# A change to a kernel

A Trainium2 kernel in raw Bass. Each change is traced through the code before it is run; then its result is given, and at the end why.

## The inputs

From the reference program:

~~~python
kernel_name = 'mk_decoder_preln_d1_seqx_r8_6f096d'
~~~

The reference program's inputs, by name, type and shape:

~~~text
x: float32 [4, 256, 256]
ctx_1024: float32 [4, 256, 128]
L0_attn_attn_norm_w: float32 [256]
L0_attn_ffn_norm_w: float32 [256]
L0_attn_qkv_w: float32 [768, 256]
L0_attn_o_w: float32 [256, 256]
L0_attn_ffn_up_w: float32 [1024, 256]
L0_attn_ffn_down_w: float32 [256, 512]
L0_xattn_Wq: float32 [128, 128]
L0_xattn_bq: float32 [128]
L0_xattn_Wk: float32 [128, 128]
L0_xattn_bk: float32 [128]
L0_ffn_w_gate: float32 [1024, 256]
L0_ffn_w_up: float32 [1024, 256]
L0_ffn_w_down: float32 [256, 1024]
~~~

## The kernel

This version passes the check below. Parts that the changes do not touch are left out, as marked.

~~~python
from contextlib import ExitStack
import numpy as np
import concourse.bass as bass
from concourse import mybir
F32 = mybir.dt.float32
BF16 = mybir.dt.bfloat16
I16 = mybir.dt.int16
ALU = mybir.AluOpType
ACT = mybir.ActivationFunctionType
AX = mybir.AxisListType
P = 128
B, S, H = 4, 256, 256
CTX = 128
TOK = B * S
TILES = TOK // P
# ... lines 16 to 21 stand in the diff
FC = FF // P
EPS = 1e-5
QMIN = 1e-5
QMAX = 127.0
ROUND = 1.5 * 2.0**23
WORD = 0x4000
ROUND_WORD = ROUND + WORD
MASKED = -1e30
TERNARY = [("qkv", HC, 3 * H), ("o", HC, H), ("down", IC, H), ("gate", HC, FF), ("up", HC, FF), ("down2", FC, H)]
STAGE_SLOTS = 2
STAGE_COLS = 2048
R = 2
VR = 3
STAGES = {
# ... lines 36 to 41 left out
    "project_qkv": ("pe", 0.65, ["z_turned"], []),
    "rope": ("dve", 1.33, ["project_qkv"], [("rope_add", R)]),
    "v_out": ("act", 0.35, ["project_qkv"], [("v_write", R)]),
    "rope_add": ("pool", 1.38, ["rope"], [("turn_qk", R)]),
    "v_write": ("sp", 0.8, ["v_out"], []),
# ... lines 47 to 60 stand in the diff
    "turn_c": ("pe", 0.1, ["quant_c"], []),
    "c_turned": ("act", 0.25, ["turn_c"], [("project_o", R)]),
    "project_o": ("pe", 0.22, ["c_turned"], []),
    "add_o": ("dve", 0.39, ["project_o", "scale_c", "centre1"], []),
    "square": ("act", 0.38, ["add_o"], []),
    "rstd2": ("pool", 1.5, ["square"], []),
    "turn_h": ("pe", 0.22, ["add_o"], []),
# ... lines 68 to 120 left out
    "store": ("sp", 0.7, ["add_out"], []),
}
FIRST_NEEDS = {"project_qkv": [("qkv_clip", 0), ("qkv_clip", 1)],
               "scale_c": [("weight_scale", 1)], "scale_a": [("weight_scale", 2)],
               "scale_f": [("weight_scale", 4)], "scale_q": [("weight_scale", 5)],
               "project_o": [("weight_out", 0)], "ffn_down": [("weight_out", 1)],
               "gate_0": [("weight_out", 3)], "ffn_down2": [("weight_out", 4)], "ffn_gate": [("fold", 0)],
               "weigh1": [("loaded", "first")], "turn_z": [("loaded", "first")], "rope": [("loaded", "rope")],
               "scores": [("loaded", "mask"), ("mask_k", 0)], "spread_v": [("clear", 0)], "rotate": [("loaded", "had")],
               "half_paired": [("weight_out", 4)]}
WARM_UP = 14
# ... lines 132 to 138 stand in the diff
               "turn_u_0": ["u_copied"], "turn_u_1": ["u_paired"],
               "hadamard_0": ["half_copied"], "hadamard_1": ["half_paired"], "ffn_down2": ["add_out"],
               "weight_sum": ["weight_scale"], "context_qk": ["context_bias", "context_bias"],
               "energy": ["energy_sum"]}
LAST_EMPTIES = {readers[k]: (name, k) for name, readers in EMPTIED_BY.items() for k in range(len(readers))
                if readers[k] not in ("context", "gated", "add_down", "weight_scale", "context_bias",
                                      "energy_sum")}
GROUPS = [(0, 1), (1, 4), (4, TILES)]
def group_of(t):
    return next(i for i, (first, after_last) in enumerate(GROUPS) if t < after_last)
TILE_LAG = 5.25
WEIGHT_RANK = [33.5, 59, -1, 32, -2.5, 161.5]
CONTEXT_RANK = -8
URGENT = {"stats1": 78, "weigh1": 24.5, "centre1": -214, "quant_z": -6, "turn_z": -71.5, "z_turned": -39,
          "project_qkv": 161, "rope": -2.5, "rope_add": 2, "v_write": 5.5, "spread_v": 199, "qk_turned": -19,
          "mask_k": 7.5, "scores": 123, "shift": 9.5, "exp": -18, "turn_p": 124.5, "p_turned": 106.5,
          "apply_p": -27, "context": -76.5, "quant_c": 26.5, "turn_c": -214, "c_turned": 2,
          "project_o": 40.5, "add_o": 6, "square": -11, "rstd2": -39.5, "turn_h": -5, "h_turned": -22,
# ... lines 157 to 167 left out
TABLE_LOAD = 1.3
TABLE_RANK = 620.0
def table_of(name):
    return "exp" if name in ("exp", "energy_exp") else "silu" if name.startswith("silu") else None
# ... lines 172 to 178 stand in the diff
    for k, (name, (engine, cost, needs, readers)) in enumerate(STAGES.items()):
        if name in EMPTIED_BY:
            last = set(EMPTIED_BY[name])
            readers = readers + [x for s in last.union(*(STAGES[l][2] for l in last)) - {name}
                                 if name in STAGES[s][2] or s in last for x in STAGES[s][3]]
        for t in range(TILES) if name != "mask_k" else (0,):
# ... lines 185 to 187 left out
    for t in range(TILES):
        i = group_of(t)
        nodes["stats1", t][2].append(("loaded", f"tokens{i}"))
        nodes["centre1", t][2].append(("rstd1", i))
        nodes["quant_z", t][2].append(("scale1", i))
        nodes["rope", t][2].append(("scale_z", i))
        nodes["v_out", t][2].append(("scale_z", i))
        nodes["mix", t][2].extend(("att_turned", 2 * (t // 2) + i) for i in range(2))
    for i, (first, after_last) in enumerate(GROUPS):
        n, rank = after_last - first, TILE_LAG * first
        nodes["norm1", i] = ("pool", 0.6 + 0.15 * n, [("stats1", t) for t in range(first, after_last)],
                             rank + URGENT.get("norm1", 0))
        nodes["rstd1", i] = ("pool", 1.1 + 0.2 * n, [("norm1", i)], rank + URGENT.get("rstd1", 0))
        nodes["scale1", i] = ("dve", 0.75, [("norm1", i)] + [("weigh1", t) for t in range(first, after_last)],
                              rank + URGENT.get("scale1", 0))
        nodes["scale_z", i] = ("pool", 0.26, [("scale1", i), ("weight_scale", 0)],
                               rank + URGENT.get("scale_z", 0))
    nodes["spread_k", 0] = ("sp", 0.01, [("qk_turned", 0)], nodes["spread_k", 0][3])
# ... lines 206 to 212 stand in the diff
    for c in range(HC):
        nodes["qkv_round", c] = ("dve", 0.45, [("weight_scale", 0)], WEIGHT_RANK[0])
        nodes["qkv_out", c] = ("act", 0.70, [("qkv_round", c)], WEIGHT_RANK[0])
        nodes["qkv_clip", c] = ("dve", 0.30, [("qkv_out", c)], WEIGHT_RANK[0])
    for i, (_, c, m) in enumerate(TERNARY):
        rank, n = WEIGHT_RANK[i], c * m / 1000
        if i < STAGE_SLOTS:
            free = [("loaded", f"weight{2 * i}")]
        else:
            j = i - STAGE_SLOTS
            free = [("weight_load", j)]
            nodes["weight_load", j] = ("sp", 0.7, [("weight_out", j - 1)] if j else [("qkv_out", 1)], rank)
        nodes["weight_abs", i] = ("act", 0.22 + (0.83 * n if i else 0.65), free, rank)
# ... lines 226 to 244 stand in the diff
    nodes = graph()
    order = {e: [] for e in ("pe", "act", "dve", "pool", "sp")}
    held = [(None, 0)] * BANKS
    taken = {}
    free_at = dict.fromkeys(order, 0.0) | FREE_AT
    end = {("loaded", what): time for what, time in LOADED.items()}
# ... lines 251 to 253 left out
    while any(waiting.values()):
        for e in order:
# ... lines 256 to 258 left out
            for node in waiting[e].items():
                _, _, after, rank = nodes[node]
# ... lines 261 to 263 left out
                if node[0] in EMPTIED_BY:
                    empty = [p for p in held if not p[0] or end.get(p[0], 1e9) <= now]
                    if len(empty) < len(EMPTIED_BY[node[0]]):
                        continue
                if table_of(node[0]) not in (None, table):
                    rank += TABLE_RANK
                if best is None or (rank, node) < best:
                    best = (rank, node)
            if best:
# ... lines 273 to 282 left out
                for n, reader in enumerate(EMPTIED_BY.get(node[0], [])):
                    p = min((i for i in range(len(held)) if not held[i][0] or end.get(held[i][0], 1e9) <= now),
                            key=lambda i: (end[held[i][0]] if held[i][0] else 0.0, i))
# ... lines 286 to 289 left out
ORDER, TAKEN, PLANNED = plan()
def build(nc, x_in, qkv_w, o_w, down_w, gate_w, upper_w, down2_w, first_in, context_in, rope_in, mask_in, up_in,
          had_in, v_scratch, x_out):
    with ExitStack() as stack:
        def sb(name, shape, dt=F32):
# ... lines 295 to 308 stand in the diff
        had, had256 = had_tables[:, 0:P], had_tables[:, P:].rearrange("p (c m) -> p c m", c=HC)
        ones = sb("ones", [P, P])
        staging = sb("staging", [P, STAGE_SLOTS, STAGE_COLS])
        ternary = [sb(f"w_{n}", [P, c * m], BF16) for n, c, m in TERNARY]
# ... lines 313 to 318 left out
        att = sb("att", [P, 2, S])
        attT = sb("attT", [P, B, HC, S])
# ... lines 321 to 324 left out
        zT = sb("zT", [P, TILES, HC, P], BF16)
        rc = sb("rc", [P, R, 2 * H])
        rs = sb("rs", [P, R, 2 * H])
        rot = sb("rot", [P, R, 2 * H])
# ... lines 329 to 335 stand in the diff
        cT = sb("cT", [P, R, HC, P], BF16)
        junk = sb("junk", [P, H], BF16)
        junk4 = sb("junk4", [P, H], BF16)
        hT = sb("hT", [P, R, HC, P])
        ga = sb("ga", [P, R, INTER])
        aT = sb("aT", [P, R, IC, P], BF16)
        xT = sb("xT", [P, R, HC, P])
        x4T = sb("x4T", [P, R, HC, P])
        fq = sb("fq", [P, R, H])
        fT = sb("fT", [P, R, HC, P], BF16)
# ... lines 346 to 354 left out
        heads = sb("heads", [P, R, 2, NH])
        banks = stack.enter_context(nc.psum_tensor("banks", [P, BANKS, 512], F32))
# ... lines 357 to 364 left out
        dve_step, act_step, pool_step = sem("dve_step"), sem("act_step"), sem("pool_step")
        names = [n for n in STAGES if STAGES[n][0] != "sp" and n not in LAST_EMPTIES]
        names += ["norm1", "rstd1", "scale1", "scale_z", "turn_att"]
        done = {n: sem("done_" + n) for n in names}
# ... lines 369 to 374 left out
        v_spread = [sem(f"v_spread{i}") for i in range(VR)]
        k_spread = [sem(f"k_spread{i}") for i in range(R)]
        stored = sem("stored")
        qkv_part = TERNARY[0][2]
# ... lines 379 to 387 stand in the diff
        def ended(stage, t):
            if stage not in LAST_EMPTIES:
                return done[stage], t + 1
            name, k = LAST_EMPTIES[stage]
# ... lines 392 to 395 left out
        def _(sp):
            def load(dst, src, s):
                sp.dma_start(dst, src).then_inc(s, 16)
            def load_weight(i, src):
                _, c, m = TERNARY[i]
                if i == STAGE_SLOTS:
                    sp.wait_ge(qkv_integer, HC)
                elif i > STAGE_SLOTS:
                    sp.wait_ge(weight_integer, i - STAGE_SLOTS)
                load(staging[:, i % STAGE_SLOTS, 0:c * m].rearrange("p (c m) -> p c m", c=c),
                     src.rearrange("(c p) m -> p c m", p=P), weight_loaded[i])
            def load_tokens(first, last):
                load(xs[:, first:last, :], x_in[first * P:last * P, :].rearrange("(t p) m -> p t m", p=P),
                     x_loaded[GROUPS.index((first, last))])
            load_tokens(*GROUPS[0])
            load(first[:, :], first_in, first_loaded)
            load_tokens(*GROUPS[1])
            load(rope_tables[:, :], rope_in, rope_loaded)
# ... lines 414 to 416 left out
            load(mask[:, :], mask_in, mask_loaded)
            load(up_tables[:, :], up_in, up_loaded)
            load(had_tables[:, :], had_in, had_loaded)
            def v_write(t):
                sp.wait_ge(*ended("v_out", t))
                if t == 0:
                    sp.wait_ge(vs_set, 1)
                sp.dma_start(v_scratch[t * P:(t + 1) * P, :],
                             vs[:, t % R].rearrange("p h g d -> p (h g d)")).then_inc(v_written[t % R], 16)
            def spread_v(t):
                sp.wait_ge(v_written[t % R], 16 * (t // R + 1))
                if t < VR:
                    sp.wait_ge(cleared[(0, 1, 3)[t]], 1)
                if t >= VR:
                    sp.wait_ge(done["apply_p"], t - VR + 1)
                w = NH // 4 * (HD + 1)
                for h4 in range(4):
                    sp.dma_start(vd[BT * h4:BT * (h4 + 1), t % VR, :, h4, :],
                                 v_scratch[t * P:(t + 1) * P, w * h4:w * (h4 + 1)].rearrange(
                                     "(j k) m -> k j m", j=JB)).then_inc(v_spread[t % VR], 16)
            def spread_k(t):
                if t == 0:
                    return
                sp.wait_ge(*ended("qk_turned", t))
                if t == 1:
# ... lines 442 to 450 stand in the diff
            sources = [qkv_w, o_w, down_w, gate_w, upper_w, down2_w]
            run = {"v_write": v_write, "spread_v": spread_v, "spread_k": spread_k, "store": store,
                   "weight_load": lambda i: load_weight(i + STAGE_SLOTS, sources[i + STAGE_SLOTS])}
            for name, t in ORDER["sp"]:
                run[name](t)
            sp.wait_ge(stored, 16 * TILES)
        @block.gpsimd
        def _(pool):
            steps = [0]
            def step(ins):
                steps[0] += 1
                ins.then_inc(pool_step, 1)
                pool.wait_ge(pool_step, steps[0])
            g = nc.gpsimd
            g.memset(ones[:, :], 1.0).then_inc(consts_set, 1)
            g.memset(vs[:, :, :, :, HD:HD + 1], 1.0).then_inc(vs_set, 1)
            g.memset(sc[:, :, 40:41], -0.5).then_inc(consts_set, 1)
            pool.wait_ge(consts_set, 2)
            def clear(i):
                out = kd[:, 1] if i == 2 else vd[:, (0, 1, None, 2)[i]]
                g.memset(out, 0.0).then_inc(cleared[i], 1)
            def norm1(i):
                first, after_last = GROUPS[i]
                pool.wait_ge(done["stats1"], after_last)
                half, both, tmp = (sc[:, first:after_last, k] for k in (40, 3, 42))
                step(g.tensor_scalar(tmp, mv[:, first:after_last, 0, 1], 1.0 + EPS, EPS * EPS, ALU.mult, ALU.add))
                g.tensor_tensor(both, tmp, half, ALU.pow).then_inc(done["norm1"], 1)
            def rstd1(i):
                first, after_last = GROUPS[i]
                half, rstd, shift, tmp = (sc[:, first:after_last, k] for k in (40, 0, 12, 43))
# ... lines 481 to 483 left out
                g.tensor_scalar(shift, shift, -1.0, 1.0, ALU.mult, ALU.mult).then_inc(done["rstd1"], 1)
            def scale_z(i):
                first, after_last = GROUPS[i]
# ... lines 487 to 489 left out
                g.tensor_scalar(sc[:, first:after_last, 6], sc[:, first:after_last, 20], wscale[:, 0:1], 1.0 / QMAX,
                                ALU.mult, ALU.mult).then_inc(done["scale_z"], 1)
            def weight_round(i):
# ... lines 493 to 498 left out
            def energy_norm(i):
                free, before = free_of("energy", i)
                pool.wait_ge(free, before + 1)
                g.tensor_scalar(att[:, i % 2, :], att[:, i % 2, :], attm[:, 2, i:i + 1], -1.0 / S,
                                ALU.mult, ALU.add).then_inc(attention_ready, 1)
            def fold(_):
                pool.wait_ge(up_loaded, 16)
                for c in range(HC):
                    last = g.tensor_scalar(upw[:, c, :], upw[:, c, :], norm2w[:, c:c + 1], 1.0, ALU.mult, ALU.mult)
                    last.then_inc(up_ready, 1)
# ... lines 509 to 520 left out
            def dequant(t, at, out, w, stage, unit=1.0):
# ... lines 522 to 524 left out
                return g.tensor_scalar(sc[:, t, out:out + 1], sc[:, t, at:at + 1], wscale[:, w:w + 1], unit,
                                       ALU.mult, ALU.mult)
            def scale_c(t):
                dequant(t, 22, 7, 1, "context").then_inc(done["scale_c"], 1)
# ... lines 529 to 535 left out
            def butterfly(t):
# ... lines 537 to 540 left out
                pairs = ha[:, t % R, :].rearrange("p (g two w) -> p two g w", two=2, w=P)
                out = hb[:, t % R, :].rearrange("p (g two w) -> p two g w", two=2, w=P)
                g.tensor_tensor(out[:, 0], pairs[:, 0], pairs[:, 1], ALU.add).then_inc(done["butterfly"], 1)
                g.tensor_tensor(out[:, 1], pairs[:, 0], pairs[:, 1], ALU.subtract).then_inc(done["butterfly"], 1)
            def rope_add(t):
# ... lines 546 to 554 stand in the diff
                pool.wait_ge(done["square"], t + 1)
                step(g.tensor_scalar(sc[:, t, 41:42], sc[:, t, 5:6], 1.0 / H, EPS, ALU.mult, ALU.add))
                g.tensor_tensor(sc[:, t, 4:5], sc[:, t, 41:42], sc[:, t, 40:41], ALU.pow)
                g.tensor_tensor(xs[:, t, :], xs[:, t, :], xhat[:, t, :], ALU.add).then_inc(done["rstd2"], 1)
            def rstd3(t):
                pool.wait_ge(done["add_down"], t + 1)
                step(g.tensor_scalar(sc[:, t, 41:42], mv[:, t, 1, 1:2], EPS, 1.0, ALU.add, ALU.mult))
                g.tensor_tensor(sc[:, t, 1:2], sc[:, t, 41:42], sc[:, t, 40:41], ALU.pow).then_inc(done["rstd3"], 1)
            def rstd4(t):
                pool.wait_ge(done["square4"], t + 1)
                step(g.tensor_scalar(sc[:, t, 41:42], sc[:, t, 14:15], 1.0 / H, EPS, ALU.mult, ALU.add))
                g.tensor_tensor(sc[:, t, 2:3], sc[:, t, 41:42], sc[:, t, 40:41], ALU.pow).then_inc(done["rstd4"], 1)
            run = {"weight_round": weight_round, "scale_z": scale_z, "scale_c": scale_c,
                   "scale_a": scale_a, "scale_f": scale_f, "scale_q": scale_q, "fold": fold, "energy_norm": energy_norm, "quant_z": quant_z,
# ... lines 569 to 574 left out
        def _(act):
            steps = [0]
            def step(ins):
                steps[0] += 1
                ins.then_inc(act_step, 1)
                act.wait_ge(act_step, steps[0])
# ... lines 581 to 600 left out
            def context_bias(i):
                act.wait_ge(context_product, i + 1)
                for k in range(2):
                    a.activation(qkx[:, i, k * 512:(k + 1) * 512], place("context_qk", i, k), ACT.Identity,
                                 bias=bqk[:, i:i + 1]).then_inc(free_of("context_qk", i, k)[0], 1)
            def energy_exp(i):
                act.wait_ge(energy_largest, i + 1)
                if i >= 2:
                    act.wait_ge(done["turn_att"], i - 1)
# ... lines 610 to 627 left out
            def v_out(t):
                act.wait_ge(done["project_qkv"], t + 1)
# ... lines 630 to 632 left out
                a.activation(vs[:, t % R, :, :, 0:HD],
                             place("project_qkv", t, 1)[:, 0:H].rearrange("p (h g d) -> p h g d", h=4, d=HD), ACT.Copy,
                             scale=sc[:, t, 6:7]).then_inc(free_of("project_qkv", t, 1)[0], 1)
            def qk_turned(t):
                if t > R:
                    act.wait_ge(k_spread[t % R], k_count(t - R))
                turned("qk", t, qkT[:, t % R], "scores")
            def exp(t):
                act.wait_ge(*ended("shift", t))
                p = pr[:, t % R]
                a.activation(p, p, ACT.Exp, scale=HD ** -0.5).then_inc(done["exp"], 1)
            def p_turned(t):
# ... lines 645 to 647 left out
            def square(t):
                act.wait_ge(*ended("add_o", t))
# ... lines 650 to 671 left out
            def quant_c(t):
                quantise(t, 22, ctx[:, t % R, :], "context").then_inc(done["quant_c"], 1)
# ... lines 674 to 692 left out
            def silu2(t, n):
# ... lines 694 to 697 left out
                a.activation(gu[:, t % R, 512 * n:512 * (n + 1)], place(f"gate_{n}", t), ACT.Silu,
                             scale=sc[:, t, 10:11]).then_inc(free_of(f"gate_{n}", t)[0], 1)
            def copied(made, t, out, before):
# ... lines 701 to 703 left out
                a.copy(out, place(made, t)).then_inc(free_of(made, t)[0], 1)
# ... lines 705 to 710 left out
            run = {"weight_abs": weight_abs, "weight_out": weight_out, "qkv_out": qkv_out,
                   "context_bias": context_bias, "energy_exp": energy_exp,
                   "att_turned": att_turned, "z_turned": z_turned, "v_out": v_out, "qk_turned": qk_turned,
                   "exp": exp, "p_turned": p_turned, "c_turned": c_turned, "square": square, "square4": square4,
# ... lines 715 to 718 left out
                   "u_copied": u_copied, "half_copied": half_copied, "q_turned_0": lambda t: q_turned(t, 0),
                   "q_turned_1": lambda t: q_turned(t, 1)}
            for name, t in ORDER["act"]:
                run[name](t)
        @block.tensor
        def _(pe):
            m = nc.tensor.matmul
            def claim(name, t, k=0):
                free, before = free_of(name, t, k)
                if before:
                    pe.wait_ge(free, before)
                return place(name, t, k)
            def turn_tile(name, t, src, chunks, after):
                pe.wait_ge(*ended(after, t))
                out = claim(name, t)
                for c in range(chunks):
                    last = nc.tensor.transpose(out[:, c * P:(c + 1) * P], src[:, c * P:(c + 1) * P], ident)
                last.then_inc(done[name], 1)
            def turn_integers(name, t, src, chunks, after):
                pe.wait_ge(*ended(after, t))
                out = claim(name, t).bitcast(BF16)
                words = src.bitcast(BF16).rearrange("p (m two) -> p two m", two=2)[:, 0]
                for c in range(chunks):
                    last = nc.tensor.transpose(out[:, c * P:(c + 1) * P], words[:, c * P:(c + 1) * P], identb)
                last.then_inc(done[name], 1)
            def product(out, left, right, chunks):
                for c in range(chunks):
                    last = m(out, left[:, c, :], right[:, c, :], start=(c == 0), stop=(c == chunks - 1))
                return last
            def weight_sum(i):
                pe.wait_ge(weight_added, i + 1)
                out = claim("weight_sum", i)
# ... lines 751 to 754 left out
            def context_qk(i):
                pe.wait_ge(context_loaded, 16)
                for n in range(2):
                    last = m(claim("context_qk", i, n), wqkT[:, i * CTX:(i + 1) * CTX],
                             ctxT[:, n * 512:(n + 1) * 512], start=True, stop=True)
                last.then_inc(context_product, 1)
            def energy(i):
                b = i // 2
                if i == 0:
                    for j, k in ((0, 0), (0, 1), (1, 0), (1, 1)):
                        free, before = free_of("context_qk", j, k)
                        pe.wait_ge(free, before + 1)
                out = claim("energy", i)
                m(out[:, 0:S], qkx[:, 0, i * P:(i + 1) * P], qkx[:, 1, b * S:(b + 1) * S],
                  start=True, stop=True).then_inc(energy_ready, 1)
            def turn_att(i):
                pe.wait_ge(attention_ready, i + 1)
                out = claim("turn_att", i)
                for c in range(HC):
                    last = nc.tensor.transpose(out[:, c * P:(c + 1) * P], att[:, i % 2, c * P:(c + 1) * P], ident)
                last.then_inc(done["turn_att"], 1)
            def turn_z(t):
                if t == 0:
                    pe.wait_ge(first_loaded, 16)
                turn_integers("turn_z", t, z[:, t, :], HC, "quant_z")
            def project_qkv(t):
                pe.wait_ge(*ended("z_turned", t))
                if t == 0:
                    pe.wait_ge(qkv_ready, HC)
                left = zT[:, t]
                product(claim("project_qkv", t, 0), left, w_qkv[:, :, 0:2 * H], HC)
                product(claim("project_qkv", t, 1)[:, 0:H], left, w_qkv[:, :, 2 * H:3 * H],
                        HC).then_inc(done["project_qkv"], 1)
            def turn_qk(t):
                turn_tile("turn_qk", t, rot[:, t % R, :], 4, "rope_add")
# ... lines 790 to 806 stand in the diff
            def apply_p(t):
                pe.wait_ge(*ended("p_turned", t))
                pe.wait_ge(v_spread[t % VR], 64 * (t // VR + 1))
# ... lines 810 to 818 stand in the diff
                turn_integers("turn_c", t, ctx[:, t % R, :], HC, "quant_c")
            def project_o(t):
                pe.wait_ge(*ended("c_turned", t))
                if t == 0:
                    pe.wait_ge(weight_integer, 1)
                product(claim("project_o", t)[:, 0:H], cT[:, t % R], w_o, HC).then_inc(done["project_o"], 1)
            def turn_h(t):
                turn_tile("turn_h", t, xhat[:, t, :], HC, "add_o")
            def ffn_up(name, t, n):
                pe.wait_ge(*ended("h_turned", t))
                if t == 0:
                    pe.wait_ge(up_ready, HC)
                product(claim(name, t), hT[:, t % R], upw[:, :, n * INTER:(n + 1) * INTER], HC).then_inc(done[name], 1)
            def turn_a(t):
                turn_integers("turn_a", t, ga[:, t % R, :], IC, "quant_a")
            def ffn_down(t):
# ... lines 835 to 837 left out
                product(claim("ffn_down", t)[:, 0:H], aT[:, t % R], w_down, IC).then_inc(done["ffn_down"], 1)
            def turn_xln(t):
                turn_tile("turn_xln", t, xs[:, t, :], HC, "add_down")
            def mix(t):
                b = t // HC
# ... lines 843 to 845 left out
                product(claim("mix", t)[:, 0:H], xT[:, t % R], attT[:, b], HC).then_inc(done["mix"], 1)
            def turn_x3(t):
                turn_tile("turn_x3", t, xs[:, t, :], HC, "add_mix")
            def rotate(t):
# ... lines 850 to 852 left out
                product(claim("rotate", t)[:, 0:H], x4T[:, t % R], had256, HC).then_inc(done["rotate"], 1)
            def turn_f(t):
                turn_integers("turn_f", t, fq[:, t % R, :], HC, "quant_f")
            def gate_up(name, t, weights, n):
# ... lines 857 to 859 left out
                product(claim(name, t), fT[:, t % R], weights[:, :, 512 * n:512 * (n + 1)],
                        HC).then_inc(done[name], 1)
            def turn_u(t, n):
                turn_tile(f"turn_u_{n}", t, gu[:, t % R, 512 * n:512 * (n + 1)], 4, f"gated2_{n}")
            def hadamard(t, n):
                pe.wait_ge(*ended("u_paired", t))
                out = claim(f"hadamard_{n}", t)
                for c, chunk in enumerate((2 * n, 2 * n + 1, 2 * n + 4, 2 * n + 5)):
                    last = m(out[:, c * P:(c + 1) * P], uT[:, t % R, chunk, :], had, start=True, stop=True)
                last.then_inc(done[f"hadamard_{n}"], 1)
            def turn_q(t, n):
                turn_integers(f"turn_q_{n}", t, hb[:, t % R, 512 * n:512 * (n + 1)], 4, f"quant_q_{n}")
            def ffn_down2(t):
# ... lines 873 to 877 left out
                for c in range(FC):
                    by_bits = 4 * (c // 2 % 2) + 2 * (c // 4) + c % 2
                    last = m(out, qT[:, t % R, c, :], w_down2[:, by_bits, :], start=(c == 0), stop=(c == FC - 1))
                last.then_inc(done["ffn_down2"], 1)
# ... lines 882 to 900 left out
        def _(dve):
            steps = [0]
            v = nc.vector
            def step(ins):
                steps[0] += 1
                ins.then_inc(dve_step, 1)
                dve.wait_ge(dve_step, steps[0])
            def empties(name, t, ins, k=0):
                ins.then_inc(free_of(name, t, k)[0], 1)
# ... lines 910 to 913 left out
            def weight_scale(i):
# ... lines 915 to 924 left out
            def qkv_round(c):
                raw = qkv_chunk(staging[:, 0], c)
                v.tensor_scalar(raw, raw, winv[:, 0:1], ROUND, ALU.mult, ALU.add).then_inc(qkv_rounded, 1)
# ... lines 928 to 933 left out
                v.tensor_reduce(attm[:, 0, i:i + 1], place("energy", i)[:, 0:S], AX.X, ALU.max,
                                negate=True).then_inc(energy_largest, 1)
            def energy_sum(i):
                dve.wait_ge(energy_powers, i + 1)
                read("energy", i, v.reciprocal(attm[:, 2, i:i + 1], attm[:, 1, i:i + 1]))
            def quant_scale(t, at, src):
                s = sc[:, t, :]
                step(v.tensor_reduce(s[:, at:at + 1], src, AX.X, ALU.max, apply_absolute_value=True))
                step(v.tensor_scalar(s[:, at:at + 1], s[:, at:at + 1], QMIN, 1.0 / QMAX, ALU.max, ALU.mult))
                return v.reciprocal(s[:, at + 1:at + 2], s[:, at:at + 1])
            def factored_quant_scale(t, at, src, norm, factor):
                s = sc[:, t, :]
                step(v.tensor_reduce(s[:, at:at + 1], src, AX.X, ALU.max, apply_absolute_value=True))
                step(v.tensor_scalar(s[:, at:at + 1], s[:, at:at + 1], s[:, norm:norm + 1], QMIN, ALU.mult, ALU.max))
                step(v.reciprocal(s[:, at + 1:at + 2], s[:, at:at + 1]))
                return v.tensor_scalar(s[:, at + 1:at + 2], s[:, at + 1:at + 2], s[:, factor:factor + 1], QMAX,
                                       ALU.mult, ALU.mult)
            def stats(t, n):
                step(v.bn_stats(bn[:, t, n, :], xs[:, t, :]))
# ... lines 953 to 956 left out
            def weigh1(t):
# ... lines 958 to 960 left out
                step(v.scalar_tensor_tensor(z[:, t, :], xs[:, t, :], mv[:, t, 0, 0:1], norm1w, ALU.subtract, ALU.mult))
                v.tensor_reduce(sc[:, t, 20:21], z[:, t, :], AX.X, ALU.max,
                                apply_absolute_value=True).then_inc(done["weigh1"], 1)
            def scale1(i):
                first, after_last = GROUPS[i]
                dve.wait_ge(done["norm1"], i + 1)
                dve.wait_ge(done["weigh1"], after_last)
                both, largest, inverse = (sc[:, first:after_last, k] for k in (3, 20, 21))
                step(v.tensor_tensor(largest, largest, both, ALU.mult))
                step(v.tensor_scalar(largest, largest, QMIN, None, ALU.max))
# ... lines 971 to 977 stand in the diff
                    dve.wait_ge(rope_loaded, 16)
# ... lines 979 to 1003 stand in the diff
                    dve.wait_ge(done["turn_c"], t - R + 1)
                c = ctx[:, t % R, :]
                sums = place("apply_p", t)[:, 0:NH * (HD + 1)].rearrange("p (h d) -> p h d", d=HD + 1)
                step(v.reciprocal(heads[:, t % R, 1, :].unsqueeze(2), sums[:, :, HD:HD + 1]))
                read("apply_p", t, v.tensor_tensor(
                    c.rearrange("p (h d) -> p h d", d=HD), sums[:, :, 0:HD],
                    heads[:, t % R, 1, :].unsqueeze(2).broadcast_to([P, NH, HD]), ALU.mult))
                quant_scale(t, 22, c).then_inc(done["context"], 1)
            def add_o(t):
                dve.wait_ge(done["project_o"], t + 1)
                dve.wait_ge(done["scale_c"], t + 1)
                empties("project_o", t, v.scalar_tensor_tensor(
                    xhat[:, t, :], place("project_o", t)[:, 0:H], sc[:, t, 7:8], xhat[:, t, :], ALU.mult, ALU.add))
            def gated(t):
# ... lines 1018 to 1020 left out
                read("ffn_value", t, v.scalar_tensor_tensor(a, place("ffn_value", t), sc[:, t, 4:5], a, ALU.mult,
                                                            ALU.mult))
                quant_scale(t, 24, a).then_inc(done["gated"], 1)
            def add_down(t):
                dve.wait_ge(done["ffn_down"], t + 1)
                dve.wait_ge(done["scale_a"], t + 1)
                read("ffn_down", t, v.scalar_tensor_tensor(
                    xs[:, t, :], place("ffn_down", t)[:, 0:H], sc[:, t, 8:9], xs[:, t, :], ALU.mult, ALU.add))
                stats(t, 1).then_inc(done["add_down"], 1)
            def add_mix(t):
                dve.wait_ge(done["mix"], t + 1)
                dve.wait_ge(done["rstd3"], t + 1)
                empties("mix", t, v.scalar_tensor_tensor(xs[:, t, :], place("mix", t)[:, 0:H], sc[:, t, 1:2],
                                                         xs[:, t, :], ALU.mult, ALU.add))
            def largest_f(t):
                dve.wait_ge(done["rotate"], t + 1)
                dve.wait_ge(done["rstd4"], t + 1)
                factored_quant_scale(t, 26, place("rotate", t)[:, 0:H], 2, 2).then_inc(done["largest_f"], 1)
# ... lines 1039 to 1048 left out
            def u_paired(t):
# ... lines 1050 to 1052 left out
                out = uT[:, t % R].rearrange("p (two c) m -> p two (c m)", two=2)
# ... lines 1054 to 1064 left out
            def add_out(t):
                dve.wait_ge(done["ffn_down2"], t + 1)
                dve.wait_ge(done["scale_q"], t + 1)
                empties("ffn_down2", t, v.scalar_tensor_tensor(
                    xs[:, t, :], place("ffn_down2", t)[:, 0:H], sc[:, t, 9:10], xs[:, t, :], ALU.mult, ALU.add))
            run = {"weight_scale": weight_scale, "qkv_abs": qkv_abs,
                   "qkv_round": qkv_round, "qkv_clip": qkv_clip, "weigh1": weigh1, "scale1": scale1,
                   "energy_max": energy_max, "energy_sum": energy_sum, "stats1": stats1,
                   "rope": rope, "mask_k": mask_k, "shift": shift, "context": context, "add_o": add_o,
                   "gated": gated, "add_down": add_down, "add_mix": add_mix, "largest_f": largest_f,
                   "gated2_0": lambda t: gated2(t, 0), "gated2_1": lambda t: gated2(t, 1),
                   "u_paired": u_paired, "half_paired": half_paired, "largest_q": largest_q, "add_out": add_out}
            for name, t in ORDER["dve"]:
                run[name](t)
# ... lines 1079 to 1094 stand in the diff
        had = np.block([[had, had], [had, -had]])
        sizes[had.shape[0]] = had
    centred = sizes[H] * (np.arange(H) > 0)
    eye = np.eye(P)
    bf16 = mybir.dt.np(BF16)
    rows = lambda w: np.tile(w[None, :], (P, 1))
    together = lambda *a: np.concatenate([w.reshape(P, -1) for w in a], axis=1)
    chunks = lambda w: w.reshape(w.shape[0] // P, P, -1).swapaxes(0, 1)
    f32 = lambda w: w.astype(np.float32)
    return [
# ... lines 1105 to 1111 stand in the diff
        ("up", together(L0_attn_ffn_norm_w.reshape(HC, P).T, chunks(L0_attn_ffn_up_w.T))),
        ("had", together(f32(sizes[P] / np.sqrt(FF)), chunks(f32(centred / np.sqrt(H))))),
    ]
def kernel(**inputs):
    import concourse.bacc as bacc
# ... lines 1117 to 1119 left out
    for name, a in layouts(**{k: np.asarray(v) for k, v in inputs.items()}):
        a = np.ascontiguousarray(a)
# ... lines 1122 to 1124 left out
    scratch = nc.dram_tensor("v_scratch", (TOK, NH * (HD + 1)), F32).ap()
    build(nc, *args, scratch, out)
    result = run_bass_kernel_spmd(nc, [arrays], core_ids=[0])
    return result.results[0]["out"].reshape(B, S, H)
~~~

## The check

Each version is built for the chip and then run in the instruction-level simulator with its race detector on. The run must end, and the outputs must be finite and agree with the reference within bounds. A version can fail by a data race, a semaphore race, a deadlock, NaN or inf, wrong values, a read of memory that it has not written, or a refusal by the build. The simulator fills memory that was never written with NaN and refuses most reads of bytes that still belong to an earlier tile. The race detector takes semaphore waits and drains, with what follows from them, as order. Queue order serves between TensorE's matmuls and transposes, except in the row-tile case below; on another engine it does not order a compute instruction's write after an earlier compute instruction's read, whatever the distance. It also counts as data races, when nothing orders them, two engines on one PSUM bank and 32-partition quadrant, reads included; two matmuls from different row tiles of one tiling mode into one bank and quadrant; and two Pool instructions in which different Q7 cores both read or both write the same 16 partitions, the cores being counted from each operand's start partition. A wait on an engine's compute instruction covers its earlier compute instructions. Most reads of SBUF or PSUM bytes last written under another tensor's name are refused, padding included.

## Change 1, to the kernel above

~~~diff
--- before.py
+++ after.py
@@ -16,6 +16,8 @@
 HC = H // P
 NH, HD, BT = 16, 16, 32
 JB = P // BT
+HALF = P // 2
+ROPE = 4 * HD // 2
 INTER = 512
 IC = INTER // P
 FF = 1024
@@ -47,14 +49,14 @@
     "spread_v": ("sp", 2.4, ["v_write"], [("apply_p", VR)]),
     "turn_qk": ("pe", 0.44, ["rope_add"], []),
     "qk_turned": ("act", 0.46, ["turn_qk"], [("scores", R), ("spread_k", R)]),
-    "mask_k": ("dve", 1.7, ["qk_turned"], []),
-    "spread_k": ("sp", 5.3, ["qk_turned"], [("scores", R)]),
-    "scores": ("pe", 1.15, ["spread_k"], []),
-    "shift": ("dve", 1.33, ["scores"], [("turn_p", R)]),
+    "mask_k": ("dve", 1.55, ["qk_turned"], []),
+    "spread_k": ("sp", 2.65, ["qk_turned"], [("scores", R)]),
+    "scores": ("pe", 0.7, ["spread_k"], []),
+    "shift": ("dve", 1.36, ["scores"], [("turn_p", R)]),
     "exp": ("act", 0.5, ["shift"], []),
     "turn_p": ("pe", 0.44, ["exp"], []),
     "p_turned": ("act", 0.46, ["turn_p"], [("apply_p", R)]),
-    "apply_p": ("pe", 0.66, ["p_turned", "spread_v"], []),
+    "apply_p": ("pe", 0.55, ["p_turned", "spread_v"], []),
     "context": ("dve", 1.47, ["apply_p"], [("turn_c", R)]),
     "quant_c": ("act", 0.37, ["context"], []),
     "scale_c": ("pool", 0.24, ["context"], []),
@@ -132,7 +134,7 @@
 BANKS = 8
 EMPTIED_BY = {"turn_" + n: [n + "_turned"] for n in ("att", "z", "qk", "p", "c", "h", "a", "xln", "x3", "f")}
 EMPTIED_BY |= {f"turn_q_{i}": [f"q_turned_{i}"] for i in range(2)}
-EMPTIED_BY |= {"project_qkv": ["rope", "v_out"], "scores": ["shift"], "apply_p": ["context"], "project_o": ["add_o"],
+EMPTIED_BY |= {"project_qkv": ["rope", "v_out"], "scores": ["shift", "shift"], "apply_p": ["context"], "project_o": ["add_o"],
                "ffn_gate": ["silu"], "ffn_value": ["gated"], "ffn_down": ["add_down"], "mix": ["add_mix"],
                "rotate": ["quant_f"],
                "gate_0": ["silu2_0"], "gate_1": ["silu2_1"], "up_0": ["gated2_0"], "up_1": ["gated2_1"],
@@ -172,7 +174,7 @@
 LATENCY = {"sp": 2.2, "act": 0.17, "pe": 0.24, "dve": 0.13, "pool": 0.12, "weight_load": 6.3}
 CLEAR_RANK = [2, -7.5, -9.5, 0]
 FREE_AT = {"pool": 1.0, "dve": 1.5, "pe": 5.5, "act": 3.0}
-LOADED = {"tokens0": 3.0, "weight0": 4.2, "weight1": 5.2, "first": 5.0, "tokens1": 6.5, "rope": 7.5, "context": 8.8,
+LOADED = {"tokens0": 3.0, "weight0": 4.2, "weight1": 5.2, "first": 5.4, "tokens1": 6.5, "rope": 7.5, "context": 8.8,
           "tokens2": 10.3, "weight2": 11.2, "mask": 11.5, "up": 14.3, "had": 15.2}
 def graph():
     nodes = {}
@@ -206,7 +208,7 @@
     nodes["spread_k", 1][2].append(("clear", 2))
     nodes["spread_v", 1][2].append(("clear", 1))
     nodes["spread_v", 2][2].append(("clear", 3))
-    for i, spent in enumerate((0.95, 0.95, 1.77, 0.95)):
+    for i, spent in enumerate((0.95, 0.95, 0.95, 0.95)):
         nodes["clear", i] = ("pool", spent, [], CLEAR_RANK[i])
     nodes["fold", 0] = ("pool", 2.25, [("loaded", "up")], FOLD_RANK)
     nodes["qkv_abs", 0] = ("dve", 0.85, [("loaded", "weight1")], WEIGHT_RANK[0])
@@ -226,19 +228,19 @@
         nodes["weight_sum", i] = ("pe", 0.3, [("weight_abs", i)] + ([] if i else [("qkv_abs", 0)]), rank)
         nodes["weight_scale", i] = ("dve", 0.33, [("weight_sum", i)], rank)
         if i:
-            nodes["weight_round", i - 1] = ("pool", 0.2 + 1.82 * n, [("weight_scale", i)], rank)
+            nodes["weight_round", i - 1] = ("pool", 0.4 + 1.82 * n, [("weight_scale", i)], rank)
             nodes["weight_out", i - 1] = ("act", 0.06 + 0.84 * n, [("weight_round", i - 1)], rank)
     for i in range(2):
-        nodes["context_qk", i] = ("pe", 1.75, [("loaded", "context")], CONTEXT_RANK)
+        nodes["context_qk", i] = ("pe", 2.5, [("loaded", "context")], CONTEXT_RANK)
         nodes["context_bias", i] = ("act", 1.1, [("context_qk", i)], CONTEXT_RANK)
     for i in range(2 * B):
         rank = CONTEXT_RANK + 2 + 2 * i
-        nodes["energy", i] = ("pe", 0.43, [("context_bias", 1)] + ([("turn_att", i - 2)] if i >= 2 else []), rank)
+        nodes["energy", i] = ("pe", 0.5, [("context_bias", 1)] + ([("turn_att", i - 2)] if i >= 2 else []), rank)
         nodes["energy_max", i] = ("dve", 0.34, [("energy", i)], rank)
         nodes["energy_exp", i] = ("act", 0.45, [("energy_max", i)] + ([("turn_att", i - 2)] if i >= 2 else []), rank)
-        nodes["energy_sum", i] = ("dve", 0.08, [("energy_exp", i)], rank)
+        nodes["energy_sum", i] = ("dve", 0.12, [("energy_exp", i)], rank)
         nodes["energy_norm", i] = ("pool", 0.44, [("energy_sum", i)], rank)
-        nodes["turn_att", i] = ("pe", 0.22, [("energy_norm", i)], rank)
+        nodes["turn_att", i] = ("pe", 0.3, [("energy_norm", i)], rank)
         nodes["att_turned", i] = ("act", 0.30, [("turn_att", i)], rank)
     return nodes
 def plan():
@@ -295,14 +297,14 @@
             return stack.enter_context(nc.sbuf_tensor(name, shape, dt))
         def sem(name):
             return stack.enter_context(nc.semaphore(name))
-        first = sb("first", [P, H + P + P // 2 + 8])
+        first = sb("first", [P, H + P + P // 2 + NH // 4])
         norm1w, ident, own_head = first[:, 0:H], first[:, H:H + P], first[:, H + P + P // 2:]
         identb = first[:, H + P:H + P + P // 2].bitcast(BF16)
         context_tables = sb("context_tables", [P, 2 + 2 * CTX + TOK])
         bqk, wqkT, ctxT = context_tables[:, 0:2], context_tables[:, 2:2 + 2 * CTX], context_tables[:, 2 + 2 * CTX:]
-        rope_tables = sb("rope_tables", [P, 2 * S // P * (HD // 2)])
-        cos, sin = (rope_tables[:, :].rearrange("p (n t d) -> p n t d", n=2, d=HD // 2)[:, n] for n in range(2))
-        mask = sb("mask", [P, NH * BT], BF16)
+        rope_tables = sb("rope_tables", [P, 2 * S // P * ROPE])
+        cos, sin = (rope_tables[:, :].rearrange("p (n t d) -> p n t d", n=2, d=ROPE)[:, n] for n in range(2))
+        mask = sb("mask", [P, NH // 2 * BT], BF16)
         up_tables = sb("up_tables", [P, HC + HC * 2 * INTER])
         norm2w, upw = up_tables[:, 0:HC], up_tables[:, HC:].rearrange("p (c m) -> p c m", c=HC)
         had_tables = sb("had_tables", [P, P + HC * H])
@@ -329,7 +331,7 @@
         vs = sb("vs", [P, R, 4, NH // 4, HD + 1])
         vd = sb("vd", [P, VR, JB, 4, NH // 4 * (HD + 1)])
         qkT = sb("qkT", [P, R, 4, P])
-        kd = sb("kd", [P, R, HC, 8, P])
+        kd = sb("kd", [P, R, HC, NH // 4, P])
         pr = sb("pr", [P, R, NH, BT])
         pT = sb("pT", [P, R, 4, P])
         ctx = sb("ctx", [P, R, H])
@@ -379,9 +381,11 @@
         def qkv_chunk(buffer, c):
             return buffer[:, c * qkv_part:(c + 1) * qkv_part]
         def k_count(t):
-            return 128 * (t // R + (1 if t % R else 0))
+            return 16 * NH // 4 * (t // R + (1 if t % R else 0))
         def place(name, t, k=0):
             return banks[:, TAKEN[name, t, k][0], :]
+        def half_scores(t, r):
+            return place("scores", t, r)[:, 0:2 * P]
         def free_of(name, t, k=0):
             i, before = TAKEN[name, t, k]
             return bank_free[i], before
@@ -442,9 +446,9 @@
                     sp.wait_ge(cleared[2], 1)
                 if t >= R:
                     sp.wait_ge(done["scores"], t - R + 1)
-                for h in range(8):
-                    sp.dma_start(kd[HD * h:HD * (h + 1), t % R, :, h, :],
-                                 qkT[HD * h:HD * (h + 1), t % R, 2:4, :]).then_inc(k_spread[t % R], 16)
+                for h in range(NH // 4):
+                    sp.dma_start(kd[h::NH // 4, t % R, :, h, :],
+                                 qkT[h::NH // 4, t % R, 2:4, :]).then_inc(k_spread[t % R], 16)
             def store(t):
                 sp.wait_ge(*ended("add_out", t))
                 sp.dma_start(x_out[t * P:(t + 1) * P, :], xs[:, t, :]).then_inc(stored, 16)
@@ -546,9 +550,9 @@
                 pool.wait_ge(*ended("rope", t))
                 if t >= R:
                     pool.wait_ge(done["turn_qk"], t - R + 1)
-                half = rot[:, t % R, :].rearrange("p (g two d) -> p two g d", two=2, d=HD // 2)
-                c = rc[:, t % R, :].rearrange("p (two g d) -> p two g d", two=2, d=HD // 2)
-                s = rs[:, t % R, :].rearrange("p (two g d) -> p two g d", two=2, d=HD // 2)
+                half = rot[:, t % R, :].rearrange("p (g two d) -> p two g d", two=2, d=ROPE)
+                c = rc[:, t % R, :].rearrange("p (two g d) -> p two g d", two=2, d=ROPE)
+                s = rs[:, t % R, :].rearrange("p (two g d) -> p two g d", two=2, d=ROPE)
                 g.tensor_tensor(half[:, 0], c[:, 0], s[:, 1], ALU.subtract)
                 g.tensor_tensor(half[:, 1], c[:, 1], s[:, 0], ALU.add).then_inc(done["rope_add"], 1)
             def rstd2(t):
@@ -790,17 +794,23 @@
             def scores(t):
                 pe.wait_ge(*ended("qk_turned", t))
                 if t == 0:
-                    pe.wait_ge(done["mask_k"], 8)
+                    pe.wait_ge(done["mask_k"], NH // 4)
                     pe.wait_ge(mask_loaded, 16)
                 else:
                     pe.wait_ge(k_spread[t % R], k_count(t))
-                out = claim("scores", t)
-                m(out, identb, mask[:, :], start=True, stop=False, skip_group_check=True)
+                claim("scores", t, 0)
+                claim("scores", t, 1)
+                parts = [(r, j) for j in range(JB) for r in range(2)]
+                for r, j in parts:
+                    m(half_scores(t, r)[BT * j:BT * (j + 1), :], identb[HALF * r:HALF * (r + 1), HALF * r:HALF * r + BT],
+                      mask[HALF * r:HALF * (r + 1), :], start=True, stop=False, skip_group_check=True,
+                      tile_position=(HALF * r, BT * j))
                 for c in range(HC):
-                    for j in range(JB):
-                        last = m(out[BT * j:BT * (j + 1), c * 256:(c + 1) * 256], qkT[:, t % R, c, BT * j:BT * (j + 1)],
-                                 kd[:, t % R, c, :, BT * j:BT * (j + 1)], start=False, stop=(c == HC - 1),
-                                 skip_group_check=True, tile_position=(0, BT * j))
+                    for r, j in parts:
+                        last = m(half_scores(t, r)[BT * j:BT * (j + 1), c * P:(c + 1) * P],
+                                 qkT[HALF * r:HALF * (r + 1), t % R, c, BT * j:BT * (j + 1)],
+                                 kd[HALF * r:HALF * (r + 1), t % R, c, :, BT * j:BT * (j + 1)], start=False,
+                                 stop=(c == HC - 1), skip_group_check=True, tile_position=(HALF * r, BT * j))
                 last.then_inc(done["scores"], 1)
             def turn_p(t):
                 turn_tile("turn_p", t, pr[:, t % R].rearrange("p h k -> p (h k)"), 4, "exp")
@@ -810,9 +820,10 @@
                 out = claim("apply_p", t)
                 W = HD + 1
                 for g in range(4):
+                    by_half = 2 * (g % 2) + g // 2
                     for j in range(JB):
                         last = m(out[BT * j:BT * (j + 1), 4 * W * g:4 * W * (g + 1)],
-                                 pT[:, t % R, g, BT * j:BT * (j + 1)], vd[:, t % VR, j, :, W * g:W * (g + 1)],
+                                 pT[:, t % R, by_half, BT * j:BT * (j + 1)], vd[:, t % VR, j, :, W * g:W * (g + 1)],
                                  start=True, stop=True, tile_position=(0, BT * j))
                 last.then_inc(done["apply_p"], 1)
             def turn_c(t):
@@ -971,7 +982,7 @@
                 step(v.reciprocal(inverse, largest))
                 v.scalar_tensor_tensor(inverse, inverse, QMAX, both, ALU.mult, ALU.mult).then_inc(done["scale1"], 1)
             def rope(t):
-                qk = place("project_qkv", t, 0).rearrange("p (g d) -> p g d", d=HD // 2)
+                qk = place("project_qkv", t, 0).rearrange("p (g d) -> p g d", d=ROPE)
                 dve.wait_ge(done["project_qkv"], t + 1)
                 dve.wait_ge(done["scale_z"], group_of(t) + 1)
                 if t == 0:
@@ -979,25 +990,31 @@
                 if t >= R:
                     dve.wait_ge(done["rope_add"], t - R + 1)
                 def times(out, table):
-                    return v.scalar_tensor_tensor(out[:, t % R, :].rearrange("p (g d) -> p g d", d=HD // 2), qk,
+                    return v.scalar_tensor_tensor(out[:, t % R, :].rearrange("p (g d) -> p g d", d=ROPE), qk,
                                                   sc[:, t, 6:7], table[:, t % 2, :].unsqueeze(1).broadcast_to(
-                                                      [P, 4 * NH, HD // 2]), ALU.mult, ALU.mult)
+                                                      [P, NH, ROPE]), ALU.mult, ALU.mult)
                 times(rc, cos)
                 empties("project_qkv", t, times(rs, sin))
             def mask_k(_):
                 dve.wait_ge(*ended("qk_turned", 0))
-                for h in range(8):
+                for h in range(NH // 4):
                     v.tensor_scalar(kd[:, 0, :, h, :], qkT[:, 0, 2:4, :], own_head[:, h:h + 1], None,
                                     ALU.mult).then_inc(done["mask_k"], 1)
             def shift(t):
                 dve.wait_ge(done["scores"], t + 1)
                 if t >= R:
                     dve.wait_ge(done["turn_p"], t - R + 1)
-                s = place("scores", t).rearrange("p (h k) -> p h k", k=BT)
-                step(v.tensor_reduce(heads[:, t % R, 0, :], s, AX.X, ALU.max))
-                empties("scores", t, v.tensor_tensor(pr[:, t % R], s,
-                                                       heads[:, t % R, 0, :].unsqueeze(2).broadcast_to([P, NH, BT]),
-                                                       ALU.subtract))
+                s = [half_scores(t, r).rearrange("p (h k) -> p h k", k=BT) for r in range(2)]
+                largest = heads[:, t % R, 0, :].rearrange("p (r h) -> p r h", r=2)
+                out = pr[:, t % R].rearrange("p (r h) k -> p r h k", r=2)
+                for r in range(2):
+                    v.tensor_reduce(largest[:, r], s[r], AX.X, ALU.max).then_inc(dve_step, 1)
+                steps[0] += 2
+                for r in range(2):
+                    dve.wait_ge(dve_step, steps[0] - 1 + r)
+                    empties("scores", t, v.tensor_tensor(out[:, r], s[r],
+                                                           largest[:, r].unsqueeze(2).broadcast_to([P, NH // 2, BT]),
+                                                           ALU.subtract), r)
             def context(t):
                 dve.wait_ge(done["apply_p"], t + 1)
                 if t >= R:
@@ -1079,16 +1096,17 @@
 def layouts(x, ctx_1024, L0_attn_attn_norm_w, L0_attn_ffn_norm_w, L0_attn_qkv_w, L0_attn_o_w, L0_attn_ffn_up_w,
             L0_attn_ffn_down_w, L0_xattn_Wq, L0_xattn_bq, L0_xattn_Wk, L0_xattn_bk, L0_ffn_w_gate, L0_ffn_w_up,
             L0_ffn_w_down):
-    qk = L0_attn_qkv_w[:2 * H].reshape(2, NH, 2, HD // 2, H).transpose(2, 0, 1, 3, 4).reshape(2 * H, H)
+    qk = L0_attn_qkv_w[:2 * H].reshape(2, NH // 4, 4, 2, HD // 2, H).transpose(3, 0, 1, 4, 2, 5).reshape(2 * H, H)
     val = L0_attn_qkv_w[2 * H:].reshape(NH // 4, 4, HD, H).transpose(1, 0, 2, 3).reshape(H, H)
     qkv = np.concatenate([qk, val]).T
     inv_freq = (1.0 / np.float32(10000.0) ** (np.arange(0, HD, 2, dtype=np.float32) / np.float32(HD))).astype(np.float32)
     angle = np.outer(np.arange(S, dtype=np.float32), inv_freq).astype(np.float32).astype(np.float64)
     by_tile = lambda a: a.reshape((S // P, P) + a.shape[1:]).swapaxes(0, 1).astype(np.float32)
-    cos = by_tile(np.cos(angle))
-    sin = by_tile(np.sin(angle))
+    four_heads = lambda a: np.repeat(a, 4, axis=1)
+    cos = by_tile(four_heads(np.cos(angle)))
+    sin = by_tile(four_heads(np.sin(angle)))
     later = np.arange(BT)[None, :] > (np.arange(P) % BT)[:, None]
-    mask = np.tile(np.where(later, MASKED, 0.0), (1, NH))
+    mask = np.tile(np.where(later, MASKED, 0.0), (1, NH // 2))
     had = np.ones((1, 1))
     sizes = {}
     while had.shape[0] < 256:
@@ -1105,7 +1123,7 @@
         ("x", x.reshape(TOK, H)), ("qkv_w", qkv), ("o_w", L0_attn_o_w.T), ("down_w", L0_attn_ffn_down_w.T),
         ("gate_w", L0_ffn_w_gate.T), ("upper_w", L0_ffn_w_up.T), ("down2_w", L0_ffn_w_down.T),
         ("first", together(rows(L0_attn_attn_norm_w), f32(eye), eye.astype(bf16).view(np.float32),
-                           f32(np.repeat(np.eye(8), HD, axis=0)))),
+                           f32(np.tile(np.eye(NH // 4), (2 * HD, 1))))),
         ("context", together(L0_xattn_bq, L0_xattn_bk, L0_xattn_Wq.T, L0_xattn_Wk.T,
                              ctx_1024.reshape(TOK, CTX).T)),
         ("rope", together(cos, sin)), ("mask", mask.astype(bf16)),
~~~

### Trace

1. The hunks in the diff's order.
- Constants: `HALF = 64`, `ROPE = 32`.
- `STAGES`: planner costs only.
- `EMPTIED_BY["scores"]`: two PSUM banks, both emptied by `shift`.
- `LOADED`, clear, weight, context and energy nodes: costs only.
- Buffers: `first` 452 columns, `rope_tables` 128, `mask` 256 bf16, `kd` [P,2,2,4,128].
- `k_count`: base 64. `half_scores` is new.
- `spread_k`: 4 DMAs with partition step 4.
- `rope_add`, `rope`: groups of 32.
- `scores`: row tiles 0 and 64, two banks. `apply_p`: permuted `pT` chunk.
- `mask_k`: 4 increments. `shift`: two halves on `dve_step`.
- `layouts`: head order, cos/sin, mask, own_head.

2. Weight order. `reshape(2, 4, 4, 2, 8, H).transpose(3, 0, 1, 4, 2, 5)` gives column = half·256 + qk·128 + hg·32 + d·4 + hl, where head = 4·hg + hl. Bank 0 of `project_qkv` takes columns 0:512, viewed as 16 groups of 32. The cos table is `np.repeat(a, 4, axis=1)`, so index d·4+hl holds angle d. Per tile it is 32 wide, two tiles, two tables: 128 columns, which equals `2 * S // P * ROPE`. The broadcast is [P,16,32] on both sides.

3. `rope_add`: `(two g d)` splits 512 as 2×8×32, with g = qk·4+hg. The output column is g·64 + half·32 + d·4 + hl. After `turn_qk`, chunk = qk·2 + hg//2 and partition = (hg%2)·64 + half·32 + d·4 + hl. Therefore partition mod 4 is hl and partition // 64 is hg%2. Both halves of a head's rotation stay inside one 64-partition row half.

4. `kd` must hold k where p%4 == h and zero elsewhere. For slot 0, `mask_k` multiplies by `own_head[:, h:h+1]`; `np.tile(np.eye(4), (32, 1))` is [128,4] with a one at p%4. All of slot 0 is written. Slot 1 is zeroed by `g.memset(kd[:, 1])`, and SP waits `cleared[2]` at t=1 before the DMAs to `kd[h::4, 1, :, h, :]`. Later tiles overwrite only the same diagonal positions. `first` is 256+128+64+4 = 452 on both sides.

5. Is a partition step of 4 allowed? It stands in dim 0 of the DMA pattern. The Trainium skill's DMA page objects to later dims stepping partitions; here the later dims are c and token inside the partition. There are 32 partitions on each side and the shapes are [32,2,128]. The four DMAs write disjoint bytes.

6. Counts. `16 * NH // 4` is 64. At t=1, slot 1: 64·(0+1)=64 after four DMAs of 16. At t=2, slot 0 receives its first spread: 64·1. t=3: 128. t=7: 64·(3+1)=256, for spreads 1,3,5,7. `qk_turned(3)` waits `k_count(1)`=64. Each wait is for the full total of DMAs issued so far, since the next spread in the slot needs the next `qk_turned`. `pe.wait_ge(done["mask_k"], 4)` matches four increments. At t=2 the DMA into slot 0 waits `done["scores"]` ≥ 1, and scores(0) waited for `mask_k`; the writes are ordered.

7. Mask matmul. The stationary `identb[64r:64r+64, 64r:64r+32]` is 64×32 and picks mask rows 64r+0..31. The mask repeats with p%32, so each quadrant j gets the right 32 rows, 256 columns wide. The host mask is 32·8 = 256. `mask_loaded` is waited at t=0.

8. Score matmul. Stationary [64,32], moving [64,4,32], output [32,128] at `c*P`. Contraction over rows with p%4==hl in half r covers all 16 dims of head hg = 2c+r. Operand partitions start at 64r, outputs at 32j, which agrees with `tile_position=(64r, 32j)`. Each output is 512 bytes in a bank.

9. Accumulation bits. `start=True` for (r,j) clears bank r × quadrant j only and sets bits over 256 columns. The two c products then add to the mask. Could a start for one (r,j) clear another? Every pair has its own bank × quadrant, so the clear stays local.

10. Could two row tiles meet in one bank and quadrant? Row tile 0 writes only `place("scores", t, 0)` and row tile 64 only `place("scores", t, 1)`. The two are claimed together; the planner's selection loop is partly left out, but it requires `len(empty) >= 2`, and `context_qk` already names one reader twice. A previous occupant written by a full-height matmul was evacuated, and `claim` waits on that free. The next occupant waits for `shift`'s increments.

11. Does one increment on the last matmul (r=1, j=3, c=1) cover row tile 0? The skill's tensor engine page measures concurrent tiled matmuls completing in program order and calls the single increment on the last sound; the check likewise counts earlier instructions of the engine as covered.

12. `shift`. With steps at N, the two reduces bring `dve_step` to N+1 and N+2; the waits are N+1 for r=0 and N+2 for r=1. Both are awaited before any later `step`. Operands are [P,8,32], with one PSUM input each. Empties go to bank k=0 and then k=1. `LAST_EMPTIES["shift"]` becomes ("scores",1), so `exp` waits for the second subtraction, which covers the first. Before rewriting `heads` and `pr`, DVE waits `done["turn_p"]` ≥ t-1, which follows `exp(t-2)` and so both subtractions. The write after read is closed across engines.

13. Is a bank released too early? Bank A is freed by the r=0 subtraction, the last read of A; its reduce is earlier. While DVE reads B, PE may write A, a different bank.

14. `apply_p`. `pr` head slot = r·8 + c·4 + hl, so its transpose chunk is 2r+c. For group g, r=g%2 and c=g//2, giving `by_half`: 0,2,1,3. Inside a chunk the rows are hl·32+k, as `vd` has them (`BT * h4`). Output columns remain in group order g, so `context` and `w_o` are unaffected.

15. New plan order. Costs may reorder the queues. `turn_att` uses `ident` without a printed wait on `first_loaded`; that wait stands in `turn_z(0)`. Context matmuls begin at 8.8 and cost 2.5 each before any energy work, while `turn_z` has `URGENT` −71.5 and `first` is loaded at about 5.4, so `turn_z(0)` should be queued first. The exact order rests partly on omitted planner lines. Extra demand for one bank is admitted only when two are empty, so execution follows a feasible plan.

16. Space: `kd` falls from 16 KiB to 8 KiB per partition, and `mask` halves; `rope_tables` grows by 384 bytes.

17. Weighing. No fault is found. The riskiest new access is the pair of row tiles writing score halves, closed by `half_scores(t, r)` placing them in separate banks. What remains uncertain is the builder's view of fp32 64×32 tiles and the stepped partition slice. The forecast is a pass.

Verdict before the run: it passes the check (chance of passing: 84 in 100).

### Result

The version passed the check.

## Why change 1 passed

A near version failed with a data race:

~~~text
RaceCondition: Single-core race (core 0)
READ(pr) without proper synchronization with prior op WRITE(pr) which is DVE instruction #99, but this READ is only synchronized with DVE instructions through #98.
Prior Instruction I-3012 : DVE TensorTensor out=[dt.float32@pr_set+256:[[1024, 128], [1, 256]]] in=[dt.float32@banks_set+2560:[[4096, 128], [1, 256]], dt.float32@heads_set+8:[[64, 128], [1, 8], [0, 32]]] op=AluOpType.subtract  update:S[bank_free5]++1
Current Instruction I-716 : ACT Activation wait:S[bank_free3]>=6 out=[dt.float32@pr_set:[[1024, 128], [1, 512]]] in=[dt.float32@pr_set:[[1024, 128], [1, 512]], 0, 0.25, 0] func=ActivationFunctionType.Exp  update:S[done_exp]++1
~~~

From that version to this one (the hunks that bear on the fault; one other is left out):

~~~diff
--- before.py
+++ after.py
@@ -385,9 +385,6 @@
         def place(name, t, k=0):
             return banks[:, TAKEN[name, t, k][0], :]
-        def scores_by_bank(t):
-            return sorted(range(2), key=lambda k: TAKEN["scores", t, k][0])
-        def both_scores(t):
-            low, high = (TAKEN["scores", t, k][0] for k in scores_by_bank(t))
-            return banks[:, low:high + 1:high - low, 0:2 * P]
+        def half_scores(t, r):
+            return place("scores", t, r)[:, 0:2 * P]
         def free_of(name, t, k=0):
             i, before = TAKEN[name, t, k]
@@ -731,6 +728,4 @@
         def _(pe):
             m = nc.tensor.matmul
-            def half_scores(t, r):
-                return both_scores(t)[:, r, :]
             def claim(name, t, k=0):
                 free, before = free_of(name, t, k)
@@ -1010,12 +1005,15 @@
                 if t >= R:
                     dve.wait_ge(done["turn_p"], t - R + 1)
-                s = both_scores(t).rearrange("p r (h k) -> p r h k", k=BT)
+                s = [half_scores(t, r).rearrange("p (h k) -> p h k", k=BT) for r in range(2)]
                 largest = heads[:, t % R, 0, :].rearrange("p (r h) -> p r h", r=2)
-                step(v.tensor_reduce(largest, s, AX.X, ALU.max))
                 out = pr[:, t % R].rearrange("p (r h) k -> p r h k", r=2)
                 for r in range(2):
-                    empties("scores", t, v.tensor_tensor(out[:, r], s[:, r],
+                    v.tensor_reduce(largest[:, r], s[r], AX.X, ALU.max).then_inc(dve_step, 1)
+                steps[0] += 2
+                for r in range(2):
+                    dve.wait_ge(dve_step, steps[0] - 1 + r)
+                    empties("scores", t, v.tensor_tensor(out[:, r], s[r],
                                                            largest[:, r].unsqueeze(2).broadcast_to([P, NH // 2, BT]),
-                                                           ALU.subtract), scores_by_bank(t)[r])
+                                                           ALU.subtract), r)
             def context(t):
                 dve.wait_ge(done["apply_p"], t + 1)
~~~

The easiest place to break is the release of the two `scores` banks. `EMPTIED_BY["scores"]` lists `shift` twice, so `LAST_EMPTIES["shift"]` keeps k = 1, and `exp` waits on the bank of `place("scores", t, 1)`. That is enough only if the last subtraction raises that bank's semaphore. Here `half_scores(t, r)` is `place("scores", t, r)` and `empties(..., r)` uses the same index, so r = 1, issued last, releases k = 1.

The near version sorted the banks: subtraction r released `scores_by_bank(t)[r]`. In the message DVE #99 writes `pr_set+256` from `banks_set+2560`, which is bank 5 (2560/512), and increments `bank_free5`. `exp`, I-716, waits `bank_free3>=6` and is covered only through #98. So k = 1 lay in bank 3, below k = 0 in bank 5; the first subtraction met the wait while `exp` reads all 512 columns, the second 256 among them.

The deciding rule is in the message and the check: a wait on an engine's compute instruction covers its earlier compute instructions, not a later one. The printed `LAST_EMPTIES` and `empties` lines supply the indices. The passing run's own bank numbers are not printed, but the index rule holds for any of them.

The trace in hindsight. The forecast was right. Step 12 decided it: `LAST_EMPTIES["shift"]` is ("scores", 1), and the second subtraction releases k = 1 and covers the first. Step 10 used the partly omitted planner loop, and step 15 guessed the queue order from ranks and costs; step 12 also relied on the partly omitted body of `ended`, which the message's `bank_free3` wait supports. The pass settles for the build and simulator the doubts of step 17 about 64×32 row tiles and the slice `kd[h::NH // 4, ...]`, and shows no fault from the order in step 15. A chip run of these is not run.

To carry over. When one stage releases several PSUM banks through separate increments and a later stage that reads what all the releasing instructions wrote waits on only one of them, check that the awaited increment sits on the last of these instructions issued, for every assignment of banks, including when the second bank has the lower number.
